# A change to a kernel

A Trainium2 kernel in raw Bass for eight cores. Each change is traced through the code before it is run; then its result is given, and at the end why.

## The inputs

From the reference program:

~~~python
kernel_name = 'mk_decoder_postln_d2_seqx_r8_5637a0'
~~~

The reference program's inputs, by name, type and shape, before any split over the cores:

~~~text
x: float32 [32, 64, 128]
ctx_1024: float32 [32, 64, 128]
mask_BxS2_bf1: bool [32, 64]
L0_attn_Wq: float32 [128, 128]
L0_attn_bq: float32 [128]
L0_attn_Wk: float32 [128, 128]
L0_attn_bk: float32 [128]
L0_attn_Wv: float32 [128, 128]
L0_attn_bv: float32 [128]
L0_xattn_Wq: float32 [128, 128]
L0_xattn_bq: float32 [128]
L0_xattn_Wk: float32 [128, 128]
L0_xattn_bk: float32 [128]
L0_xattn_Wv: float32 [128, 128]
L0_xattn_bv: float32 [128]
L0_xattn_Wo: float32 [128, 128]
L0_xattn_bo: float32 [128]
L0_ffn_Wq: float32 [128, 128]
L0_ffn_bq: float32 [128]
L0_ffn_Wk: float32 [128, 128]
L0_ffn_bk: float32 [128]
L0_ffn_Wv: float32 [128, 128]
L0_ffn_bv: float32 [128]
L0_ffn_Wo: float32 [128, 128]
L0_ffn_bo: float32 [128]
L0_ffn_Wg: float32 [128, 8]
L0_ffn_bg: float32 [8]
L0_ffn_W1: float32 [8, 128, 512]
L0_ffn_b1: float32 [8, 512]
L0_ffn_W2: float32 [8, 512, 128]
L0_ffn_b2: float32 [8, 128]
L1_attn_w_qkv: float32 [128, 384]
L1_attn_b_qkv: float32 [384]
L1_attn_w_out: float32 [128, 128]
L1_attn_b_out: float32 [128]
L1_xattn_Wq: float32 [128, 128]
L1_xattn_bq: float32 [128]
L1_xattn_Wk: float32 [128, 128]
L1_xattn_bk: float32 [128]
L1_xattn_Wv: float32 [128, 128]
L1_xattn_bv: float32 [128]
L1_xattn_Wo: float32 [128, 128]
L1_xattn_bo: float32 [128]
L1_xattn_g0: float32 [128]
L1_xattn_b0: float32 [128]
L1_xattn_g1: float32 [128]
L1_xattn_b1: float32 [128]
L1_ffn_router_w: float32 [8, 128]
L1_ffn_w_gate: float32 [8, 256, 128]
L1_ffn_w_up: float32 [8, 256, 128]
L1_ffn_w_down: float32 [8, 128, 256]
~~~

## The kernel

This version passes the check below. Parts that the changes do not touch are left out, as marked.

~~~python
from contextlib import ExitStack
import concourse.bass as bass
from concourse import mybir
F32 = mybir.dt.float32
F16 = mybir.dt.float16
BF16 = mybir.dt.bfloat16
U8 = mybir.dt.uint8
ALU = mybir.AluOpType
ACT = mybir.ActivationFunctionType
AX = mybir.AxisListType.X
P = 128
D = 128
SEQ = 64
BATCH = 32
CORES = 8
CORE_SEQS = BATCH // CORES
TOKENS = CORE_SEQS * SEQ
TILES = TOKENS // P
PAIR = P // SEQ
HEADS = 16
HD = D // HEADS
GROUPS = 4
GH = HEADS // GROUPS
HALF = HEADS // 2 * SEQ
VW = HD + 1
E = 8
D0 = 512 // P
F1 = 256 // P
INNER = (D0, F1)
BANK = 512
RING = 4
HIDDEN = 6
Y_RING = (2, 4)
BIASES, BIASED = 8, 3
LAG = 4
EPS = 1e-5
MHA_SCALE = float(HD) ** -0.5
ONE_SCALE = float(D) ** -0.5
ROPE_SCALE = 0.125
MASKED = -1e8
ATT = [["0q", "0k", "0v", "row 0v"],
# ... lines 42 to 45 left out
def att_width(name):
    return E if "gate" in name else D
W_OF = {}
W_PARTS = [0]
for part in ATT:
    at = W_PARTS[-1]
# ... lines 52 to 55 left out
W_ATT = W_PARTS[-1]
# ... lines 57 to 61 left out
W_MIX = W_DN1 + E * F1 * D
LOAD, PART = 2048, 512
COLS = ["0q", "0k", "0q partner", "0k partner", "m0k", "m2k", "m0q", "1q", "1k", "m1q", "m1k", "m2q", "m0v", "m1v"]
C_OF = {name: n for n, name in enumerate(COLS)}
C_B1 = len(COLS)
N_COLS = C_B1 + E * D0
K_ID, K_ROPE, K_BLOCK, K_GROUP = 0, P, P + SEQ, P + SEQ + GH
K_SIGN = K_GROUP + GROUPS
K_IOTA = K_SIGN + 1
K_ROPE_Q = K_IOTA + E
N_CONST = K_ROPE_Q + SEQ
H_X, H_CONST = 0, TOKENS
H_COLS = H_CONST + N_CONST
N_HEAD = H_COLS + N_COLS
CLOCK = {"start": (5, 0), "x0T": (1, 1), "v0": (2, 2), "o0": (1, 1), "v2ctx": (3, 3), "xT": (1, 1), "q": (1, 1), "m0.o": (0, 2),
         "m1.o": (0, 2), "m2.o": (0, 6), "oT": (1, 1), "m0.w": (1, 5), "m1.w": (1, 5), "v1": (4, 1), "o1": (1, 1), "w1": (1, 1),
         "zT": (1, 1), "m2.w": (0, 4), "x6T": (1, 1), "y": (3, 3), "s": (4, 0), "att0": (0, 0), "m2.y": (5, 0), "lb": (6, 0)}
class Signal:
    def __init__(self, sem, steps, inc=1):
        self.sem, self.steps, self.inc, self.given = sem, list(steps), inc, 0
        self.value = {x: (n + 1) * inc for n, x in enumerate(self.steps)}
        assert len(self.value) == len(self.steps)
    def after(self, step):
        return self.sem, self.value[step]
    def done(self, step):
        assert self.steps[self.given] == step, (self.steps[self.given], step)
        self.given += 1
        return self.sem, self.inc
def tensor_steps():
    first = ["x0T", "qk0", "v0", "ctxT", "s0", "kctx", "pT0", "o0", "v2ctx"]
    heads = {m: [f"m{m}.xT", f"m{m}.q", f"m{m}.s0", f"m{m}.s1", f"m{m}.pT0", f"m{m}.pT1", f"m{m}.o", f"m{m}.oT", f"m{m}.w"]
             for m in range(3)}
    heads[1].insert(2, "m1.kv")
    heads[2].insert(2, "m2.qt")
    second = ["x2T", "qk1", "v1", "s1", "pT1", "o1", "w1", "zT", "g0", "gT", "gb"]
    return first + heads[0] + second + heads[1] + heads[2] + ["x6T", "g1"]
def q_by_scalar(m, i):
    return m == 1 or i == 1
def pt1_by_scalar(m, i):
    return m == 2 or i == 0
def scalar_steps(i):
    first = ["x0T", "ctxT", "p0", "k2", "pT0"]
    heads = {m: [f"m{m}.xT"] + [f"m{m}.q"] * q_by_scalar(m, i) + [f"m{m}.p0"] + ([f"m{m}.p1", f"m{m}.pt0"] if i else [f"m{m}.pt0", f"m{m}.p1"]) + [f"m{m}.pt1"] * pt1_by_scalar(m, i)
             + [f"m{m}.oT"] for m in range(3)}
    norm = {n: [f"{n}.ln", f"{n}.rstd"] for n in ("l0", "l1", "l2", "l3")}
    second = ["x2T", "q1", "p1", "pT1", "o1", "zT", "z16", "g0", "gT"]
    return (first + norm["l0"] + heads[0] + norm["l1"] + second + norm["l2"] + heads[1] + norm["l3"] + heads[2]
            + ["gelu", "x16", "x6T"])
def vector_steps(i):
    def norm(n, pool=False, affine=False):
        return [f"{n}.stats", f"{n}.var"] + [f"{n}.ve"] * pool + [f"{n}.a"] * affine + [n]
    first = ["q0", "k0", "v0", "nm0", "k0ctx", "vctx", "rec0", "y0"]
    heads = {m: [f"m{m}.q"] * (not q_by_scalar(m, i)) + ["m1.kbd", "m1.v"] * (m == 1) + ["m2.qt"] * (m == 2)
             + [f"m{m}.mx0", f"m{m}.sc0", f"m{m}.mx1", f"m{m}.sc1"] + [f"m{m}.pt1"] * (not pt1_by_scalar(m, i))
             + [f"m{m}.den", f"m{m}.o"] + ["m2.oq"] * (m == 2) for m in range(3)}
    second = ["k1", "v1", "xb", "nm1", "rec1", "z", "z16", "gnm", "grec", "gates0", "yx", "yb"]
    return (first + norm("l0") + ["v2ctx"] + heads[0] + norm("l1") + second + norm("l2") + heads[1] + norm("l3")
            + heads[2] + norm("la", True, True) + ["m2.shift", "m2.y"] + norm("lb", True, True) + norm("l4", True)
            + ["x16"] + norm("l5", True))
def pool_steps():
    return ["k0", "k2", "la", "lb", "l4", "l5"]
def build(nc, t):
    ctx = ExitStack()
    with ctx:
        def sb(name, shape, dt=F32):
            return ctx.enter_context(nc.sbuf_tensor(name, shape, dt))
        def sem(name):
            return ctx.enter_context(nc.semaphore(name))
        watt = sb("watt", [P, W_ATT])
# ... lines 131 to 133 left out
        b2 = sb("b2", [E, D])
# ... lines 135 to 141 left out
        kmask = sb("kmask", [P, TILES, P])
# ... lines 143 to 145 left out
        cs = sb("cs", [P, TILES, D])
        ys = sb("ys", [P, TILES, D])
        zs = sb("zs", [P, TILES, D])
        xT = sb("xT", [P, TILES, P])
        ctxT = sb("ctxT", [P, TILES, P])
        k0T = sb("k0T", [P, TILES, P])
# ... lines 152 to 160 left out
        p1 = sb("p1", [P, TILES, SEQ])
        p1T = sb("p1T", [SEQ, TILES, P])
# ... lines 163 to 168 left out
        stats = sb("stats", [P, TILES, 6])
        mv = sb("mv", [P, TILES, 2])
        ve = sb("ve", [P, TILES, 1])
        rstd = sb("rstd", [P, TILES, 1])
# ... lines 173 to 180 left out
        banks = {x: [ctx.enter_context(nc.psum_tensor(f"bank_{x}{i}", [P, BANK], F32)) for i in range(TILES)] for x in "abcx"}
        head_in, ctx_in = sem("head_in"), sem("ctx_in")
        watt_in = [sem(f"watt_in{n}") for n in range(len(W_PARTS) - 1)]
        mask_in, b2_in, stored = sem("mask_in"), sem("b2_in"), sem("stored")
        loads = [0, 2, 1, 3] + list(range(W_GA1 // LOAD, W_MIX // LOAD))
# ... lines 186 to 188 left out
        filled, rotated, masked, idle_filled = sem("filled"), sem("rotated"), sem("masked"), sem("idle_filled")
        wmix_lo = Signal(sem("wmix_lo"), parts)
        pe_did = [Signal(sem(f"tensor_did{i}"), tensor_steps()) for i in range(TILES)]
        act_did = [Signal(sem(f"scalar_did{i}"), scalar_steps(i)) for i in range(TILES)]
        dve_did = [Signal(sem(f"vector_did{i}"), vector_steps(i)) for i in range(TILES)]
# ... lines 194 to 211 left out
        def h32_after(c):
            return (h32_by_vector if c in h32_by_vector.value else h32_by_scalar).after(c)
        def lo_after(c):
            return (lo_by_v if c in lo_by_v.value else lo_by_pool).after(c)
        def used_after(c):
            f, n = c
            return h_used.after(c) if c in h_used.value else y_full.after((f, n // INNER[f]))
        def lockstep(chain):
            live = [chain(i) for i in range(TILES)]
            while live:
                live = [c for c in live if next(c, "ended") != "ended"]
        xs = head[:, H_X:H_X + TOKENS].rearrange("p (t d) -> p t d", t=TILES)
        kc = head[:, H_CONST:H_CONST + N_CONST]
        cols = head[:, H_COLS:H_COLS + N_COLS]
        def weight(name):
            return watt[:, W_OF[name]:W_OF[name] + att_width(name)]
        def parity(ap, u):
            return ap.rearrange("p (j u i) -> p u j i", u=2, i=HD)[:, u]
        def row(name):
            return weight("row " + name)
        def col(name):
            return cols[:, C_OF[name]:C_OF[name] + 1]
        def at_bank(x, i, a=0, n=P):
            return banks[x][i][:, a:a + n]
        def scores(i, hb):
            return banks["ab"[hb]][i][:].rearrange("p (h k) -> p h k", k=SEQ)
        def attended(i):
            return at_bank("b", i, 0, HEADS * VW).rearrange("p (h w) -> p h w", h=HEADS)
        def up_bank(n):
            return banks["ab"[n % 2]][n % RING // 2]
        def y_bank(f, e):
            n = e % Y_RING[f]
            return banks["x"][n][:, 0:TOKENS] if n < 2 else banks["c"][n - 2][:, TOKENS:2 * TOKENS]
        def by_seq(ap):
            return ap.rearrange("p (s k) -> p s k", s=PAIR)
        def blocks(ap):
            return ap.unsqueeze(1).broadcast_to([P, GH, P])
        block_mask = kc[:, K_BLOCK:K_BLOCK + GH].unsqueeze(2).broadcast_to([P, GH, P])
        group_mask = kc[:, K_GROUP:K_GROUP + GROUPS].unsqueeze(2).broadcast_to([P, GROUPS, P])
        @block.sync
        def _(sp):
            sp.dma_start(head[:], t["head"]).then_inc(head_in, 16)
            sp.dma_start(cs[:].rearrange("p t d -> p (t d)"), t["ctx"]).then_inc(ctx_in, 16)
            at = slice(W_PARTS[1], W_PARTS[2])
            sp.dma_start(watt[:, at], t["watt"][:, at]).then_inc(watt_in[1], 16)
            sp.dma_start(b2[:], t["b2"]).then_inc(b2_in, 16)
            for n in loads:
                if n == W_GA1 // LOAD:
                    sp.wait_ge(wmix_hi_in[loads[W_GA1 // LOAD - 1]], 16)
                sp.dma_start(wmix32[:, n * LOAD:(n + 1) * LOAD], t["wmix"][:, n * LOAD:(n + 1) * LOAD]).then_inc(wmix32_in[n], 16)
            for i in range(TILES):
                sp.wait_ge(*dve_did[i].after("l5"))
                sp.dma_start(t["out"][i * P:(i + 1) * P], xs[:, i]).then_inc(stored, 16)
            sp.wait_ge(stored, 16 * TILES)
        @block.tensor
        def _(pe):
            mm = nc.tensor.matmul
            def transpose(out, src, n=P):
                return nc.tensor.transpose(out, src, kc[0:n, K_ID:K_ID + n])
            def prod3(out, left, right, first=True, last=True, check=False):
                mm(out, left(0), right(0), start=first, stop=False, skip_group_check=check)
                mm(out, left(0), right(1), start=False, stop=False, skip_group_check=check)
                return mm(out, left(1), right(0), start=False, stop=last, skip_group_check=check)
            def keep_clock(step, i, x="a"):
                for _ in range(CLOCK[step][i]):
                    mm(banks[x][i][:], idle[:, 0:P], idle[:], start=True, stop=True)
            def project(out, name, src):
                return mm(out, weight(name), src, start=True, stop=True)
            def with_bias(out, name):
                mm(out, first_row[:], row(name), start=True, stop=False)
            def project_tokens(out, src, name):
                return mm(out, src, weight(name), start=True, stop=True)
            def values_of(out, name, src):
                for b in range(PAIR):
                    for u in range(2):
                        last = mm(out[64 * u:64 * u + 64, b * 64:(b + 1) * 64], src[:, b * SEQ:(b + 1) * SEQ], parity(weight(name), u),
                                  start=True, stop=True)
                return last
            def single(i, a):
                pe.wait_ge(*act_did[i].after("x2T" if a else "x0T"))
                if a == 0:
                    pe.wait_ge(rotated, 1)
                for n, (x, at) in enumerate((("x", P), ("c", 0))):
                    last = mm(at_bank(x, i, at), weight(f"1{'qk'[n]}") if a else rot[:, n * D:(n + 1) * D], xT[:, i], start=True, stop=True)
                last.then_inc(*pe_did[i].done(f"qk{a}"))
                for b in range(PAIR):
                    last = mm(at_bank("a", i, b * D)[0:SEQ], xT[:, i, b * SEQ:(b + 1) * SEQ], weight(f"{a}v"), start=True, stop=True)
                last.then_inc(*pe_did[i].done(f"v{a}"))
                if a == 0:
                    pe.wait_ge(ctx_in, 16)
                    transpose(at_bank("b", i), cs[:, i]).then_inc(*pe_did[i].done("ctxT"))
                yield
                if a:
                    pe.wait_ge(*act_did[i].after("q1"))
                pe.wait_ge(*dve_did[i].after(f"k{a}"))
                for b in range(PAIR):
                    at = slice(b * SEQ, (b + 1) * SEQ)
                    last = mm(at_bank("x", i, 3 * P, SEQ)[at], qT[:, i, at], kT[:, i, at], start=True, stop=True)
                last.then_inc(*pe_did[i].done(f"s{a}"))
                if a == 0:
                    pe.wait_ge(*act_did[i].after("ctxT"))
                    pe.wait_ge(watt_in[1], 16)
                    project(at_bank("b", i, P), "m0k", ctxT[:, i])
                    values_of(at_bank("b", i, 2 * P), "m0v", ctxT[:, i])
                    project(at_bank("c", i, P), "m2k", ctxT[:, i]).then_inc(*pe_did[i].done("kctx"))
                yield
                pe.wait_ge(*dve_did[i].after(f"v{a}"))
                keep_clock(f"v{a}", i)
                pe.wait_ge(*act_did[i].after(f"p{a}"))
                transpose(at_bank("a", i, 2 * P)[0:SEQ], p1[:, i]).then_inc(*pe_did[i].done(f"pT{a}"))
                yield
                pe.wait_ge(*act_did[i].after(f"pT{a}"))
                for b in range(PAIR):
                    at = slice(b * SEQ, (b + 1) * SEQ)
                    if a:
                        last = mm(at_bank("x", i)[:, at], v1[:, i, b], p1T[:, i, at], start=True, stop=True)
                    else:
                        last = mm(at_bank("x", i)[at], p1T[:, i, at], v1[:, i, b], start=True, stop=True)
                last.then_inc(*pe_did[i].done(f"o{a}"))
                keep_clock(f"o{a}", i)
                yield
                if a == 0:
                    pe.wait_ge(*act_did[i].after("k2"))
                    values_of(at_bank("c", i, 2 * P), "m2v", k2T[:, i]).then_inc(*pe_did[i].done("v2ctx"))
                    keep_clock("v2ctx", i)
                else:
# ... lines 338 to 341 left out
            def mha(i, m, normed):
                pe.wait_ge(*dve_did[i].after(normed))
                transpose(at_bank("x", i), xs[:, i]).then_inc(*pe_did[i].done(f"m{m}.xT"))
                keep_clock("xT", i)
                yield
                pe.wait_ge(*act_did[i].after(f"m{m}.xT"))
                project(at_bank("x", i, P), f"m{m}q", xT[:, i]).then_inc(*pe_did[i].done(f"m{m}.q"))
                if m == 1:
                    project(at_bank("c", i), "m1k", xT[:, i])
                    values_of(at_bank("c", i, P), "m1v", xT[:, i]).then_inc(*pe_did[i].done("m1.kv"))
                if m == 2:
                    mm(at_bank("c", i), xT[:, i], weight("m2q"), start=True, stop=True).then_inc(*pe_did[i].done("m2.qt"))
                keep_clock("q", i)
                if m == 0:
                    pe.wait_ge(masked, 4)
                    pe.wait_ge(*dve_did[i].after("vctx"))
                    for hb in range(2):
                        for b in range(PAIR):
                            at = slice(b * SEQ, (b + 1) * SEQ)
                            mm(banks["ab"[hb]][i][at, :], first_row16[:], amask[:, i, at].unsqueeze(1).broadcast_to([P, HEADS // 2, SEQ]),
                               start=True, stop=False, skip_group_check=True)
                yield
                pe.wait_ge(*(act_did if q_by_scalar(m, i) else dve_did)[i].after(f"m{m}.q"))
                pe.wait_ge(*(dve_did[i].after("m1.kbd") if m == 1 else pool_did[i].after(f"k{m}")))
                for g in range(GROUPS):
# ... lines 367 to 373 left out
                def transposed(hb):
                    pe.wait_ge(*act_did[i].after(f"m{m}.p{hb}"))
                    for j in range(4):
                        last = transpose(at_bank("ca"[hb], i, j * P), probs[:, i, hb, j * P:(j + 1) * P])
                    last.then_inc(*pe_did[i].done(f"m{m}.pT{hb}"))
                def attend(hb):
                    pe.wait_ge(*(dve_did if hb and not pt1_by_scalar(m, i) else act_did)[i].after(f"m{m}.pt{hb}"))
                    for j in range(4):
                        for b in range(PAIR):
                            last = mm(at_bank("b", i, (4 * hb + j) * 2 * VW, 2 * VW)[64 * b:64 * b + 64], pt[:, i, hb, j * P + b * SEQ:j * P + (b + 1) * SEQ],
                                      vpad[m][:, i, b, 4 * hb + j].rearrange("p u w -> p (u w)"), start=True, stop=True)
                    if hb == 1:
                        last.then_inc(*pe_did[i].done(f"m{m}.o"))
                        keep_clock(f"m{m}.o", i)
# ... lines 388 to 413 left out
            def before_mixture0(i):
                if i == 0:
                    pe.wait_ge(idle_filled, 1)
                    keep_clock("start", i)
                pe.wait_ge(head_in, 16)
                transpose(at_bank("x", i), xs[:, i]).then_inc(*pe_did[i].done("x0T"))
                keep_clock("x0T", i)
                pe.wait_ge(watt_in[0], 16)
                yield
                yield from single(i, 0)
                pe.wait_ge(filled, 3)
                pe.wait_ge(watt_in[2], 16)
                yield from mha(i, 0, "l0")
                pe.wait_ge(*dve_did[i].after("l1"))
                transpose(at_bank("x", i), xs[:, i]).then_inc(*pe_did[i].done("x2T"))
                keep_clock("xT", i)
                yield
                yield from single(i, 1)
                pe.wait_ge(*dve_did[i].after("z"))
                transpose(at_bank("x", i), zs[:, i]).then_inc(*pe_did[i].done("zT"))
                keep_clock("zT", i)
                yield
                pe.wait_ge(*act_did[i].after("zT"))
                with_bias(at_bank("c", i, P, E), "gate")
                mm(at_bank("c", i, P, E), xT[:, i], weight("gate 0"), start=False, stop=True).then_inc(*pe_did[i].done("g0"))
                yield
            def gate_biases(i):
                pe.wait_ge(*dve_did[i].after("gates0"))
                transpose(at_bank("c", i, 3 * P)[0:E], gates[:, 0, i]).then_inc(*pe_did[i].done("gT"))
                yield
            def add_gate_biases(i):
                pe.wait_ge(*act_did[i].after("gT"))
                pe.wait_ge(b2_in, 16)
                mm(at_bank("c", i), gatesT[:, i], b2[:], start=True, stop=True).then_inc(*pe_did[i].done("gb"))
                yield
            def before_mixture1(i):
                pe.wait_ge(watt_in[3], 16)
                yield from mha(i, 1, "l2")
                yield from mha(i, 2, "l3")
                if i == 0:
                    for step in ("m2.y", "lb"):
                        pe.wait_ge(*dve_did[i].after(step))
                        keep_clock(step, i)
                pe.wait_ge(*dve_did[i].after("l4"))
                transpose(at_bank("x", i), xs[:, i]).then_inc(*pe_did[i].done("x6T"))
                keep_clock("x6T", i)
                yield
            def gate_scores(i):
                pe.wait_ge(*act_did[i].after("x6T"))
                mm(at_bank("c", i, P, E), xT[:, i], weight("gate 1"), start=True, stop=True).then_inc(*pe_did[i].done("g1"))
                yield
            def mixture(f):
# ... lines 466 to 512 left out
        def _(act):
            go = nc.scalar.activation
            def copied(i, step, dst, src):
                act.wait_ge(*pe_did[i].after(step))
                go(dst, src, ACT.Copy).then_inc(*act_did[i].done(step))
            def norm(i, name):
                act.wait_ge(*dve_did[i].after(f"{name}.var"))
                go(ve[:, i], mv[:, i, 1:2], ACT.Ln, bias=eps[:]).then_inc(*act_did[i].done(f"{name}.ln"))
                act.wait_ge(*act_did[i].after(f"{name}.ln"))
                go(rstd[:, i], ve[:, i], ACT.Exp, scale=-0.5).then_inc(*act_did[i].done(f"{name}.rstd"))
                yield
            def softmax(i, a):
                act.wait_ge(*dve_did[i].after(f"nm{a}"))
                go(p1[:, i], at_bank("x", i, 3 * P, SEQ), ACT.Exp, bias=sm[:, i, 1:2],
                   accum_out=sm[:, i, 2:3]).then_inc(*act_did[i].done(f"p{a}"))
                yield
                if a == 0:
                    act.wait_ge(*pe_did[i].after("kctx"))
                    go(k2T[:, i], at_bank("c", i, P), ACT.Identity, bias=col("m2k")).then_inc(*act_did[i].done("k2"))
                copied(i, f"pT{a}", p1T[:, i], at_bank("a", i, 2 * P)[0:SEQ])
                yield
            def mha(i, m):
                copied(i, f"m{m}.xT", xT[:, i], at_bank("x", i))
                yield
                if q_by_scalar(m, i):
                    act.wait_ge(*pe_did[i].after(f"m{m}.q"))
                    for g in range(GROUPS):
                        at = slice(32 * g, 32 * g + 32)
                        last = go(qz[at, i, g], at_bank("x", i, P)[at], ACT.Identity, bias=col(f"m{m}q")[at])
                    last.then_inc(*act_did[i].done(f"m{m}.q"))
                yield
                def exp(hb):
                    act.wait_ge(*dve_did[i].after(f"m{m}.sc{hb}"))
                    go(probs[:, i, hb], probs[:, i, hb], ACT.Exp, scale=MHA_SCALE).then_inc(*act_did[i].done(f"m{m}.p{hb}"))
                exp(0)
                if i:
                    exp(1)
                    yield
                act.wait_ge(*pe_did[i].after(f"m{m}.pT0"))
                go(pt[:, i, 0], banks["c"][i][:], ACT.Copy).then_inc(*act_did[i].done(f"m{m}.pt0"))
                if i == 0:
                    exp(1)
                yield
                if pt1_by_scalar(m, i):
                    act.wait_ge(*pe_did[i].after(f"m{m}.pT1"))
                    go(pt[:, i, 1], banks["a"][i][:], ACT.Copy).then_inc(*act_did[i].done(f"m{m}.pt1"))
                    if m == 2 and i == TILES - 1:
                        nc.scalar.preload_act_table_set("gelu_and_others")
                    yield
                if m == 2 and i == 0:
                    yield
                if m < 2:
                    act.wait_ge(*pe_did[i].after(f"m{m}.oT"))
                    go(oT[:, i], at_bank("c", i), ACT.Identity, bias=col(f"m{m}v")).then_inc(*act_did[i].done(f"m{m}.oT"))
                    yield
                else:
                    copied(i, f"m{m}.oT", oT[:, i], at_bank("c", i))
            def before_mixture0(i):
                copied(i, "x0T", xT[:, i], at_bank("x", i))
                yield
                copied(i, "ctxT", ctxT[:, i], at_bank("b", i))
                yield
                yield from softmax(i, 0)
                act.wait_ge(filled, 3)
                yield from norm(i, "l0")
                yield from mha(i, 0)
                yield from norm(i, "l1")
                copied(i, "x2T", xT[:, i], at_bank("x", i))
                yield
                act.wait_ge(*pe_did[i].after("qk1"))
                act.wait_ge(rotated, 3)
                go(qT[:, i], at_bank("x", i, P), ACT.Identity, bias=col("1q"), scale=ONE_SCALE).then_inc(*act_did[i].done("q1"))
                yield
                yield from softmax(i, 1)
                copied(i, "o1", oT[:, i], at_bank("x", i))
                yield
                copied(i, "zT", xT[:, i], at_bank("x", i))
                go(x16[:, 0, 0, i * P:(i + 1) * P], at_bank("x", i), ACT.Copy).then_inc(*act_did[i].done("z16"))
                yield
                act.wait_ge(*dve_did[i].after("gnm"))
                go(ge[:, i], at_bank("c", i, P, E), ACT.Exp, bias=sm[:, i, 1:2], accum_out=sm[:, i, 2:3]).then_inc(*act_did[i].done("g0"))
                yield
            def gate_biases(i):
                copied(i, "gT", gatesT[:, i], at_bank("c", i, 3 * P)[0:E])
                yield
            def before_mixture1(i):
# ... lines 599 to 601 left out
                yield from mha(i, 2)
                act.wait_ge(*pe_did[i].after("m2.w"))
                go(ys[:, i], at_bank("x", i, 2 * P), ACT.Gelu).then_inc(*act_did[i].done("gelu"))
                if i == TILES - 1:
                    nc.scalar.preload_act_table_set("silu_and_others")
                yield
                act.wait_ge(*pe_did[i].after("x6T"))
                go(x16[:, 1, 0, i * P:(i + 1) * P], at_bank("x", i), ACT.Copy).then_inc(*act_did[i].done("x16"))
                yield
                act.wait_ge(*dve_did[i].after("x16"))
                copied(i, "x6T", xT[:, i], at_bank("x", i))
                yield
            def mixture0():
                for n in range(E * D0):
                    c = (0, n)
                    bias = cols[:, C_B1 + n:C_B1 + n + 1]
                    act.wait_ge(*up_full.after(c))
                    if n >= HIDDEN:
                        act.wait_ge(*used_after((0, n - HIDDEN)))
                    go(h16[:, n % HIDDEN, 0], up_bank(n)[:, 0:TOKENS], ACT.Relu, bias=bias).then_inc(*hi_done.done(c))
                    if c in h32_by_scalar.value:
                        if n >= HIDDEN:
                            act.wait_ge(*lo_after((0, n - HIDDEN)))
                        go(h32[:, n % HIDDEN], up_bank(n)[:, 0:TOKENS], ACT.Relu, bias=bias).then_inc(*h32_by_scalar.done(c))
                    if n == BIASES:
                        lockstep(gate_biases)
            def mixture1():
                for n in range(E * F1 + 1):
                    if n < E * F1:
                        c = (1, n)
                        act.wait_ge(*up_full.after(c))
                        if n >= HIDDEN:
                            act.wait_ge(*lo_after((1, n - HIDDEN)))
                        go(h32[:, n % HIDDEN], up_bank(n)[:, 0:TOKENS], ACT.Silu).then_inc(*silu_done.done(c))
                    if n == 4:
                        act.wait_ge(*gate_link.after(12))
                        go(gw[:, 2:4], gw[:, 0:2], ACT.Tanh, scale=0.5).then_inc(gate_tanh, 1)
                    if n >= 1:
                        c = (1, n - 1)
                        act.wait_ge(*h32_by_vector.after(c))
                        if n - 1 >= HIDDEN:
                            act.wait_ge(*used_after((1, n - 1 - HIDDEN)))
                        go(h16[:, (n - 1) % HIDDEN, 0], h32[:, (n - 1) % HIDDEN], ACT.Copy).then_inc(*hi_done.done(c))
            def weights(n):
                at = slice(W_PARTS[n], W_PARTS[n + 1])
                act.dma_start(watt[:, at], t["watt"][:, at]).then_inc(watt_in[n], 16)
            weights(0)
            nc.scalar.preload_act_table_set("natural_log_exp_and_others")
            act.dma_start(kmask8[:], t["mask"]).then_inc(mask_in, 16)
            weights(2)
            weights(3)
            act.wait_ge(head_in, 16)
            lockstep(before_mixture0)
            mixture0()
            lockstep(before_mixture1)
            mixture1()
        @block.vector
        def _(dve):
            v = nc.vector
            tt, stt = v.tensor_tensor, v.scalar_tensor_tensor
            def norm_stats(i, name, src):
                v.bn_stats(stats[:, i], src).then_inc(*dve_did[i].done(f"{name}.stats"))
                dve.wait_ge(*dve_did[i].after(f"{name}.stats"))
                v.bn_aggr(mv[:, i], stats[:, i]).then_inc(*dve_did[i].done(f"{name}.var"))
            def norm(i, name, src, pool=False, gain=None, shift=None, dst=None):
                dst = xs[:, i] if dst is None else dst
                norm_stats(i, name, src)
                if pool:
                    dve.wait_ge(*dve_did[i].after(f"{name}.var"))
                    v.tensor_scalar(ve[:, i], mv[:, i, 1:2], EPS, None, ALU.add).then_inc(*dve_did[i].done(f"{name}.ve"))
                if gain is not None:
                    dve.wait_ge(*dve_did[i].after(f"{name}.var"))
                    stt(zs[:, i], src, mv[:, i, 0:1], gain, ALU.subtract, ALU.mult).then_inc(*dve_did[i].done(f"{name}.a"))
                yield
                dve.wait_ge(*(pool_did[i].after(name) if pool else act_did[i].after(f"{name}.rstd")))
                if gain is None:
                    last = v.tensor_scalar(dst, src, mv[:, i, 0:1], rstd[:, i], ALU.subtract, ALU.mult)
                else:
                    dve.wait_ge(*dve_did[i].after(f"{name}.a"))
                    last = stt(dst, zs[:, i], rstd[:, i], shift, ALU.mult, ALU.add)
                last.then_inc(*dve_did[i].done(name))
                yield
            def place_values(i, m, src, step):
                for u in range(2):
                    at = slice(64 * u, 64 * u + 64)
                    last = v.tensor_copy(vpad[m][at, i, :, :, u, 0:HD], src[at].rearrange("p (b j d) -> p b j d", b=PAIR, d=HD))
                last.then_inc(*dve_did[i].done(step))
            def single(i, a):
                dve.wait_ge(*pe_did[i].after(f"qk{a}"))
                if a == 0:
                    for n, (x, dst) in enumerate((("q", qT), ("k", kT))):
                        rope = kc[:, (K_ROPE_Q, K_ROPE)[n]:(K_ROPE_Q, K_ROPE)[n] + SEQ].unsqueeze(1).broadcast_to([P, PAIR, SEQ])
                        stt(by_seq(dst[:, i]), by_seq(at_bank("xc"[n], i, (P, 0)[n])), col(f"0{x}"), rope, ALU.add, ALU.mult).then_inc(*dve_did[i].done(f"{x}0"))
                else:
                    v.tensor_scalar(kT[:, i], at_bank("c", i), col("1k"), None, ALU.add).then_inc(*dve_did[i].done("k1"))
                dve.wait_ge(*pe_did[i].after(f"v{a}"))
                tt(v1[:, i], at_bank("a", i, 0, PAIR * D)[0:SEQ].rearrange("p (b d) -> p b d", b=PAIR), row(f"{a}v")[0:SEQ].unsqueeze(1).broadcast_to([SEQ, PAIR, D]),
                   ALU.add).then_inc(*dve_did[i].done(f"v{a}"))
                if a:
                    tt(zs[:, i], xs[:, i], row("1o"), ALU.add).then_inc(*dve_did[i].done("xb"))
                yield
                dve.wait_ge(*pe_did[i].after(f"s{a}"))
                v.reduce_max(sm[:, i, 1:2], at_bank("x", i, 3 * P, SEQ), AX, negate=True).then_inc(*dve_did[i].done(f"nm{a}"))
                yield
                if a == 0:
                    if i == 0:
                        mask()
                    yield from context(i)
                dve.wait_ge(*act_did[i].after(f"p{a}"))
                v.reciprocal(sm[:, i, 3:4], sm[:, i, 2:3]).then_inc(*dve_did[i].done(f"rec{a}"))
                dve.wait_ge(*dve_did[i].after(f"rec{a}"))
                yield
            def mask():
                seqs = (lambda ap: ap.rearrange("p t (s k) -> p (t s) k", s=PAIR))
                dve.wait_ge(mask_in, 16)
                v.tensor_copy(kmask[:].rearrange("p t k -> p (t k)"), kmask8[:]).then_inc(masked, 1)
                dve.wait_ge(masked, 1)
                v.reduce_max(seq_any[:], seqs(kmask[:]), AX).then_inc(masked, 1)
                dve.wait_ge(masked, 2)
                tt(seqs(ctx_low[:]), seqs(kmask[:]), seq_any[:].unsqueeze(2).broadcast_to([P, TILES * PAIR, SEQ]), ALU.subtract).then_inc(masked, 1)
                dve.wait_ge(masked, 3)
                v.tensor_scalar(amask[:], ctx_low[:], -MASKED / MHA_SCALE, None, ALU.mult).then_inc(masked, 1)
            def context(i):
                dve.wait_ge(masked, 4)
                dve.wait_ge(*pe_did[i].after("kctx"))
                stt(k0T[:, i], at_bank("b", i, P), col("m0k"), kmask[:, i], ALU.add, ALU.mult).then_inc(*dve_did[i].done("k0ctx"))
                dve.wait_ge(filled, 3)
                place_values(i, 0, at_bank("b", i, 2 * P), "vctx")
                yield
            def mha(i, m):
                if not q_by_scalar(m, i):
                    dve.wait_ge(*pe_did[i].after(f"m{m}.q"))
                    stt(qz[:, i], blocks(at_bank("x", i, P)), col(f"m{m}q"), group_mask, ALU.add, ALU.mult).then_inc(*dve_did[i].done(f"m{m}.q"))
                if m == 1:
                    dve.wait_ge(*pe_did[i].after("m1.kv"))
                    stt(kbd[1][:, i], blocks(at_bank("c", i)), col("m1k"), block_mask, ALU.add, ALU.mult).then_inc(*dve_did[i].done("m1.kbd"))
                    place_values(i, 1, at_bank("c", i, P), "m1.v")
                if m == 2:
                    dve.wait_ge(*pe_did[i].after("m2.qt"))
                    dve.wait_ge(rotated, 4)
                    tt(qt[:, i], at_bank("c", i), row("m2q"), ALU.add).then_inc(*dve_did[i].done("m2.qt"))
                yield
                for hb in range(2):
                    dve.wait_ge(*pe_did[i].after(f"m{m}.s{hb}"))
                    v.reduce_max(mx[:, i, hb], scores(i, hb), AX).then_inc(*dve_did[i].done(f"m{m}.mx{hb}"))
                    dve.wait_ge(*dve_did[i].after(f"m{m}.mx{hb}"))
                    tt(probs[:, i, hb].rearrange("p (h k) -> p h k", k=SEQ), scores(i, hb),
                       mx[:, i, hb].unsqueeze(2).broadcast_to([P, HEADS // 2, SEQ]), ALU.subtract).then_inc(*dve_did[i].done(f"m{m}.sc{hb}"))
                yield
                if not pt1_by_scalar(m, i):
                    dve.wait_ge(*pe_did[i].after(f"m{m}.pT1"))
                    v.tensor_copy(pt[:, i, 1], banks["a"][i][:]).then_inc(*dve_did[i].done(f"m{m}.pt1"))
                if i or m < 2:
                    yield
                dve.wait_ge(*pe_did[i].after(f"m{m}.o"))
                v.reciprocal(rden[:, i], attended(i)[:, :, HD]).then_inc(*dve_did[i].done(f"m{m}.den"))
                dve.wait_ge(*dve_did[i].after(f"m{m}.den"))
                tt(os_[:, i], attended(i)[:, :, 0:HD], rden[:, i].unsqueeze(2).broadcast_to([P, HEADS, HD]), ALU.mult).then_inc(*dve_did[i].done(f"m{m}.o"))
                yield
            def residual(i, m, name):
                dve.wait_ge(*pe_did[i].after(f"m{m}.w"))
                yield from norm(i, name, at_bank("x", i, 2 * P))
            def before_mixture0(i):
                yield from single(i, 0)
                dve.wait_ge(*pe_did[i].after("o0"))
                stt(at_bank("x", i, 2 * P), at_bank("x", i), sm[:, i, 3:4], xs[:, i], ALU.mult, ALU.add).then_inc(*dve_did[i].done("y0"))
                dve.wait_ge(*dve_did[i].after("y0"))
                yield from norm(i, "l0", at_bank("x", i, 2 * P))
                dve.wait_ge(*pe_did[i].after("v2ctx"))
                place_values(i, 2, at_bank("c", i, 2 * P), "v2ctx")
                yield from mha(i, 0)
                yield from residual(i, 0, "l1")
                yield from single(i, 1)
                dve.wait_ge(*pe_did[i].after("w1"))
                dve.wait_ge(*dve_did[i].after("xb"))
                stt(zs[:, i], at_bank("c", i), sm[:, i, 3:4], zs[:, i], ALU.mult, ALU.add).then_inc(*dve_did[i].done("z"))
                yield
                dve.wait_ge(*act_did[i].after("z16"))
                at = slice(i * P, (i + 1) * P)
                tt(x16[:, 0, 1, at], at_bank("x", i), x16[:, 0, 0, at], ALU.subtract).then_inc(*dve_did[i].done("z16"))
                yield
                dve.wait_ge(*pe_did[i].after("g0"))
                v.reduce_max(sm[:, i, 1:2], at_bank("c", i, P, E), AX, negate=True).then_inc(*dve_did[i].done("gnm"))
                yield
            def gates0(i):
                dve.wait_ge(*act_did[i].after("g0"))
                v.reciprocal(sm[:, i, 3:4], sm[:, i, 2:3]).then_inc(*dve_did[i].done("grec"))
                dve.wait_ge(*dve_did[i].after("grec"))
                v.tensor_scalar(gates[:, 0, i], ge[:, i], sm[:, i, 3:4], None, ALU.mult).then_inc(*dve_did[i].done("gates0"))
                yield
            def residuals(i):
                tt(ys[:, i], zs[:, i], xs[:, i], ALU.add).then_inc(*dve_did[i].done("yx"))
                yield
            def add_biases(i):
                dve.wait_ge(*pe_did[i].after("gb"))
                dve.wait_ge(*y_read.after((0, BIASED - 1)))
                tt(ys[:, i], ys[:, i], at_bank("c", i), ALU.add).then_inc(*dve_did[i].done("yb"))
                yield
            def weigh(f, e):
# ... lines 801 to 817 left out
            def mixture0():
                inner = D0
                for n in range(E * D0 + LAG):
                    c = (0, n)
                    if n == 3:
                        lockstep(residuals)
                    if c in h32_by_vector.value:
                        bias = cols[:, C_B1 + n:C_B1 + n + 1]
                        dve.wait_ge(*hi_done.after(c))
                        if n >= HIDDEN:
                            dve.wait_ge(*lo_after((0, n - HIDDEN)))
                        v.tensor_scalar(h32[:, n % HIDDEN], up_bank(n)[:, 0:TOKENS], bias, 0.0, ALU.add, ALU.max).then_inc(*h32_by_vector.done(c))
                    if c in lo_by_v.value:
                        dve.wait_ge(*hi_done.after(c))
                        dve.wait_ge(*h32_after(c))
                        tt(h16[:, n % HIDDEN, 1], h32[:, n % HIDDEN], h16[:, n % HIDDEN, 0], ALU.subtract).then_inc(*lo_by_v.done(c))
                    if n >= LAG and (n - LAG) % inner == inner - 1:
                        weigh(0, (n - LAG) // inner)
                        if (n - LAG) // inner == BIASED - 1:
                            lockstep(add_biases)
            def gates1():
# ... lines 839 to 842 left out
                def spread(ap):
                    return ap.unsqueeze(2).broadcast_to([P, TILES, E])
                def first_of(vals, top, c, onehot, n):
                    tt(onehot, vals, spread(top), ALU.is_equal).then_inc(*gate_link.done(n))
                    dve.wait_ge(*gate_link.after(n))
                    stt(tmp, onehot, -float(E), iota, ALU.mult, ALU.add).then_inc(*gate_link.done(n + 1))
                    dve.wait_ge(*gate_link.after(n + 1))
                    yield
# ... lines 851 to 944 left out
            def leave(i):
                dve.wait_ge(*y_read.after((1, E - 1)))
                yield from norm(i, "l5", ys[:, i], pool=True)
# ... lines 948 to 966 left out
            def split(n):
                at = slice(n * PART, (n + 1) * PART)
                pool.wait_ge(wmix32_in[n * PART // LOAD], 16)
                pool.wait_ge(wmix_hi_in[n * PART // LOAD], 16)
                g.tensor_tensor(wmix[:, 1, at], wmix32[:, at], wmix[:, 0, at], ALU.subtract).then_inc(*wmix_lo.done(n))
            def key_blocks(i, m):
                pool.wait_ge(*(act_did[i].after("k2") if m else dve_did[i].after("k0ctx")))
                g.tensor_tensor(kbd[m][:, i], blocks((k2T if m else k0T)[:, i]), block_mask, ALU.mult).then_inc(*pool_did[i].done(f"k{m}"))
            def power(i, name):
                pool.wait_ge(*dve_did[i].after(f"{name}.ve"))
                g.tensor_tensor(rstd[:, i], ve[:, i], half[:], ALU.pow).then_inc(*pool_did[i].done(name))
            def lo(f, n):
                c = (f, n)
                pool.wait_ge(*hi_done.after(c))
                pool.wait_ge(*h32_after(c))
                g.tensor_tensor(h16[:, n % HIDDEN, 1], h32[:, n % HIDDEN], h16[:, n % HIDDEN, 0], ALU.subtract).then_inc(*lo_by_pool.done(c))
            def load_hi(n):
                pool.dma_start(wmix[:, 0, n * LOAD:(n + 1) * LOAD], t["wmix"][:, n * LOAD:(n + 1) * LOAD]).then_inc(wmix_hi_in[n], 16)
# ... lines 985 to 1047 left out
    def att(name):
        return np.broadcast_to(bias[name[4:]][None], (P, att_width(name))) if name.startswith("row ") else proj[name]
    watt = np.concatenate([att(name) for part in ATT for name in part], axis=1)
# ... lines 1051 to 1073 left out
    def by_tile(a):
        return a.reshape(TILES, P, D).transpose(1, 0, 2).reshape(P, TOKENS)
# ... lines 1076 to 1081 left out
def kernel(**inputs):
    import numpy as np
    import concourse.bacc as bacc
    from concourse.bass_utils import run_bass_kernel_spmd
    nc = bacc.Bacc("TRN2", target_bir_lowering=False, num_devices=CORES)
    cores = [{"in_" + name: np.ascontiguousarray(a) for name, a in core.items()} for core in _arrays(inputs)]
    t = {name[3:]: nc.dram_tensor(name, a.shape, mybir.dt.from_np(a.dtype), kind="ExternalInput").ap() for name, a in cores[0].items()}
    t["out"] = nc.dram_tensor("out", (TOKENS, D), F32, kind="ExternalOutput").ap()
    build(nc, t)
    r = run_bass_kernel_spmd(nc, cores, core_ids=list(range(CORES)))
    return np.concatenate([core["out"].reshape(CORE_SEQS, SEQ, D) for core in r.results], axis=0)
~~~

## The check

Each version is built for the chip and then run in the instruction-level simulator with its race detector on. The run must end, and the outputs must be finite and agree with the reference within bounds. A version can fail by a data race, a semaphore race, a deadlock, NaN or inf, wrong values, a read of memory that it has not written, or a refusal by the build. The simulator fills memory that was never written with NaN and refuses most reads of bytes that still belong to an earlier tile. The race detector takes semaphore waits and drains, with what follows from them, as order. Queue order serves between TensorE's matmuls and transposes, except in the row-tile case below; on another engine it does not order a compute instruction's write after an earlier compute instruction's read, whatever the distance. It also counts as data races, when nothing orders them, two engines on one PSUM bank and 32-partition quadrant, reads included; two matmuls from different row tiles of one tiling mode into one bank and quadrant; and two Pool instructions in which different Q7 cores both read or both write the same 16 partitions, the cores being counted from each operand's start partition. A wait on an engine's compute instruction covers its earlier compute instructions. Most reads of SBUF or PSUM bytes last written under another tensor's name are refused, padding included.

## Change 1, to the kernel above

~~~diff
--- before.py
+++ after.py
@@ -73,7 +73,7 @@
 H_X, H_CONST = 0, TOKENS
 H_COLS = H_CONST + N_CONST
 N_HEAD = H_COLS + N_COLS
-CLOCK = {"start": (5, 0), "x0T": (1, 1), "v0": (2, 2), "o0": (1, 1), "v2ctx": (3, 3), "xT": (1, 1), "q": (1, 1), "m0.o": (0, 2),
+CLOCK = {"start": (5, 0), "x0T": (1, 1), "v0": (2, 2), "o0": (0, 1), "v2ctx": (3, 3), "xT": (1, 1), "q": (1, 1), "m0.o": (0, 2),
          "m1.o": (0, 2), "m2.o": (0, 6), "oT": (1, 1), "m0.w": (1, 5), "m1.w": (1, 5), "v1": (4, 1), "o1": (1, 1), "w1": (1, 1),
          "zT": (1, 1), "m2.w": (0, 4), "x6T": (1, 1), "y": (3, 3), "s": (4, 0), "att0": (0, 0), "m2.y": (5, 0), "lb": (6, 0)}
 class Signal:
@@ -88,7 +88,7 @@
         self.given += 1
         return self.sem, self.inc
 def tensor_steps():
-    first = ["x0T", "qk0", "v0", "ctxT", "s0", "kctx", "pT0", "o0", "v2ctx"]
+    first = ["x0T", "qk0", "v0", "s0", "ctxT", "pT0", "kctx", "o0", "v2ctx"]
     heads = {m: [f"m{m}.xT", f"m{m}.q", f"m{m}.s0", f"m{m}.s1", f"m{m}.pT0", f"m{m}.pT1", f"m{m}.o", f"m{m}.oT", f"m{m}.w"]
              for m in range(3)}
     heads[1].insert(2, "m1.kv")
@@ -100,7 +100,7 @@
 def pt1_by_scalar(m, i):
     return m == 2 or i == 0
 def scalar_steps(i):
-    first = ["x0T", "ctxT", "p0", "k2", "pT0"]
+    first = ["x0T", "p0", "ctxT", "pT0", "k2"]
     heads = {m: [f"m{m}.xT"] + [f"m{m}.q"] * q_by_scalar(m, i) + [f"m{m}.p0"] + ([f"m{m}.p1", f"m{m}.pt0"] if i else [f"m{m}.pt0", f"m{m}.p1"]) + [f"m{m}.pt1"] * pt1_by_scalar(m, i)
              + [f"m{m}.oT"] for m in range(3)}
     norm = {n: [f"{n}.ln", f"{n}.rstd"] for n in ("l0", "l1", "l2", "l3")}
@@ -110,12 +110,12 @@
 def vector_steps(i):
     def norm(n, pool=False, affine=False):
         return [f"{n}.stats", f"{n}.var"] + [f"{n}.ve"] * pool + [f"{n}.a"] * affine + [n]
-    first = ["q0", "k0", "v0", "nm0", "k0ctx", "vctx", "rec0", "y0"]
+    first = ["q0", "k0", "v0", "nm0", "rec0", "y0", "l0.stats", "l0.var", "k0ctx", "l0", "vctx"]
     heads = {m: [f"m{m}.q"] * (not q_by_scalar(m, i)) + ["m1.kbd", "m1.v"] * (m == 1) + ["m2.qt"] * (m == 2)
              + [f"m{m}.mx0", f"m{m}.sc0", f"m{m}.mx1", f"m{m}.sc1"] + [f"m{m}.pt1"] * (not pt1_by_scalar(m, i))
              + [f"m{m}.den", f"m{m}.o"] + ["m2.oq"] * (m == 2) for m in range(3)}
     second = ["k1", "v1", "xb", "nm1", "rec1", "z", "z16", "gnm", "grec", "gates0", "yx", "yb"]
-    return (first + norm("l0") + ["v2ctx"] + heads[0] + norm("l1") + second + norm("l2") + heads[1] + norm("l3")
+    return (first + ["v2ctx"] + heads[0] + norm("l1") + second + norm("l2") + heads[1] + norm("l3")
             + heads[2] + norm("la", True, True) + ["m2.shift", "m2.y"] + norm("lb", True, True) + norm("l4", True)
             + ["x16"] + norm("l5", True))
 def pool_steps():
@@ -252,10 +252,15 @@
         def _(sp):
             sp.dma_start(head[:], t["head"]).then_inc(head_in, 16)
             sp.dma_start(cs[:].rearrange("p t d -> p (t d)"), t["ctx"]).then_inc(ctx_in, 16)
-            at = slice(W_PARTS[1], W_PARTS[2])
-            sp.dma_start(watt[:, at], t["watt"][:, at]).then_inc(watt_in[1], 16)
-            sp.dma_start(b2[:], t["b2"]).then_inc(b2_in, 16)
+            sp.wait_ge(head_in, 16)
+            for n in (1, 2):
+                at = slice(W_PARTS[n], W_PARTS[n + 1])
+                sp.dma_start(watt[:, at], t["watt"][:, at]).then_inc(watt_in[n], 16)
             for n in loads:
+                if n == loads[2]:
+                    at = slice(W_PARTS[3], W_PARTS[4])
+                    sp.dma_start(watt[:, at], t["watt"][:, at]).then_inc(watt_in[3], 16)
+                    sp.dma_start(b2[:], t["b2"]).then_inc(b2_in, 16)
                 if n == W_GA1 // LOAD:
                     sp.wait_ge(wmix_hi_in[loads[W_GA1 // LOAD - 1]], 16)
                 sp.dma_start(wmix32[:, n * LOAD:(n + 1) * LOAD], t["wmix"][:, n * LOAD:(n + 1) * LOAD]).then_inc(wmix32_in[n], 16)
@@ -294,12 +299,11 @@
                 for n, (x, at) in enumerate((("x", P), ("c", 0))):
                     last = mm(at_bank(x, i, at), weight(f"1{'qk'[n]}") if a else rot[:, n * D:(n + 1) * D], xT[:, i], start=True, stop=True)
                 last.then_inc(*pe_did[i].done(f"qk{a}"))
+                if a == 0:
+                    yield
                 for b in range(PAIR):
                     last = mm(at_bank("a", i, b * D)[0:SEQ], xT[:, i, b * SEQ:(b + 1) * SEQ], weight(f"{a}v"), start=True, stop=True)
                 last.then_inc(*pe_did[i].done(f"v{a}"))
-                if a == 0:
-                    pe.wait_ge(ctx_in, 16)
-                    transpose(at_bank("b", i), cs[:, i]).then_inc(*pe_did[i].done("ctxT"))
                 yield
                 if a:
                     pe.wait_ge(*act_did[i].after("q1"))
@@ -308,18 +312,21 @@
                     at = slice(b * SEQ, (b + 1) * SEQ)
                     last = mm(at_bank("x", i, 3 * P, SEQ)[at], qT[:, i, at], kT[:, i, at], start=True, stop=True)
                 last.then_inc(*pe_did[i].done(f"s{a}"))
+                yield
+                if a == 0:
+                    pe.wait_ge(ctx_in, 16)
+                    transpose(at_bank("b", i), cs[:, i]).then_inc(*pe_did[i].done("ctxT"))
+                pe.wait_ge(*dve_did[i].after(f"v{a}"))
+                keep_clock(f"v{a}", i)
+                pe.wait_ge(*act_did[i].after(f"p{a}"))
+                transpose(at_bank("a", i, 2 * P)[0:SEQ], p1[:, i]).then_inc(*pe_did[i].done(f"pT{a}"))
+                yield
                 if a == 0:
                     pe.wait_ge(*act_did[i].after("ctxT"))
                     pe.wait_ge(watt_in[1], 16)
                     project(at_bank("b", i, P), "m0k", ctxT[:, i])
-                    values_of(at_bank("b", i, 2 * P), "m0v", ctxT[:, i])
+                    values_of(at_bank("c", i, 3 * P), "m0v", ctxT[:, i])
                     project(at_bank("c", i, P), "m2k", ctxT[:, i]).then_inc(*pe_did[i].done("kctx"))
-                yield
-                pe.wait_ge(*dve_did[i].after(f"v{a}"))
-                keep_clock(f"v{a}", i)
-                pe.wait_ge(*act_did[i].after(f"p{a}"))
-                transpose(at_bank("a", i, 2 * P)[0:SEQ], p1[:, i]).then_inc(*pe_did[i].done(f"pT{a}"))
-                yield
                 pe.wait_ge(*act_did[i].after(f"pT{a}"))
                 for b in range(PAIR):
                     at = slice(b * SEQ, (b + 1) * SEQ)
@@ -354,7 +361,7 @@
                 keep_clock("q", i)
                 if m == 0:
                     pe.wait_ge(masked, 4)
-                    pe.wait_ge(*dve_did[i].after("vctx"))
+                    pe.wait_ge(*dve_did[i].after("k0ctx"))
                     for hb in range(2):
                         for b in range(PAIR):
                             at = slice(b * SEQ, (b + 1) * SEQ)
@@ -527,10 +534,13 @@
                    accum_out=sm[:, i, 2:3]).then_inc(*act_did[i].done(f"p{a}"))
                 yield
                 if a == 0:
+                    copied(i, "ctxT", ctxT[:, i], at_bank("b", i))
+                copied(i, f"pT{a}", p1T[:, i], at_bank("a", i, 2 * P)[0:SEQ])
+                yield
+                if a == 0:
                     act.wait_ge(*pe_did[i].after("kctx"))
                     go(k2T[:, i], at_bank("c", i, P), ACT.Identity, bias=col("m2k")).then_inc(*act_did[i].done("k2"))
-                copied(i, f"pT{a}", p1T[:, i], at_bank("a", i, 2 * P)[0:SEQ])
-                yield
+                    yield
             def mha(i, m):
                 copied(i, f"m{m}.xT", xT[:, i], at_bank("x", i))
                 yield
@@ -569,8 +579,6 @@
                     copied(i, f"m{m}.oT", oT[:, i], at_bank("c", i))
             def before_mixture0(i):
                 copied(i, "x0T", xT[:, i], at_bank("x", i))
-                yield
-                copied(i, "ctxT", ctxT[:, i], at_bank("b", i))
                 yield
                 yield from softmax(i, 0)
                 act.wait_ge(filled, 3)
@@ -642,14 +650,9 @@
                         if n - 1 >= HIDDEN:
                             act.wait_ge(*used_after((1, n - 1 - HIDDEN)))
                         go(h16[:, (n - 1) % HIDDEN, 0], h32[:, (n - 1) % HIDDEN], ACT.Copy).then_inc(*hi_done.done(c))
-            def weights(n):
-                at = slice(W_PARTS[n], W_PARTS[n + 1])
-                act.dma_start(watt[:, at], t["watt"][:, at]).then_inc(watt_in[n], 16)
-            weights(0)
+            act.dma_start(watt[:, 0:W_PARTS[1]], t["watt"][:, 0:W_PARTS[1]]).then_inc(watt_in[0], 16)
             nc.scalar.preload_act_table_set("natural_log_exp_and_others")
             act.dma_start(kmask8[:], t["mask"]).then_inc(mask_in, 16)
-            weights(2)
-            weights(3)
             act.wait_ge(head_in, 16)
             lockstep(before_mixture0)
             mixture0()
@@ -694,6 +697,8 @@
                         stt(by_seq(dst[:, i]), by_seq(at_bank("xc"[n], i, (P, 0)[n])), col(f"0{x}"), rope, ALU.add, ALU.mult).then_inc(*dve_did[i].done(f"{x}0"))
                 else:
                     v.tensor_scalar(kT[:, i], at_bank("c", i), col("1k"), None, ALU.add).then_inc(*dve_did[i].done("k1"))
+                if a == 0:
+                    yield
                 dve.wait_ge(*pe_did[i].after(f"v{a}"))
                 tt(v1[:, i], at_bank("a", i, 0, PAIR * D)[0:SEQ].rearrange("p (b d) -> p b d", b=PAIR), row(f"{a}v")[0:SEQ].unsqueeze(1).broadcast_to([SEQ, PAIR, D]),
                    ALU.add).then_inc(*dve_did[i].done(f"v{a}"))
@@ -706,11 +711,11 @@
                 if a == 0:
                     if i == 0:
                         mask()
-                    yield from context(i)
                 dve.wait_ge(*act_did[i].after(f"p{a}"))
                 v.reciprocal(sm[:, i, 3:4], sm[:, i, 2:3]).then_inc(*dve_did[i].done(f"rec{a}"))
                 dve.wait_ge(*dve_did[i].after(f"rec{a}"))
-                yield
+                if a:
+                    yield
             def mask():
                 seqs = (lambda ap: ap.rearrange("p t (s k) -> p (t s) k", s=PAIR))
                 dve.wait_ge(mask_in, 16)
@@ -721,13 +726,6 @@
                 tt(seqs(ctx_low[:]), seqs(kmask[:]), seq_any[:].unsqueeze(2).broadcast_to([P, TILES * PAIR, SEQ]), ALU.subtract).then_inc(masked, 1)
                 dve.wait_ge(masked, 3)
                 v.tensor_scalar(amask[:], ctx_low[:], -MASKED / MHA_SCALE, None, ALU.mult).then_inc(masked, 1)
-            def context(i):
-                dve.wait_ge(masked, 4)
-                dve.wait_ge(*pe_did[i].after("kctx"))
-                stt(k0T[:, i], at_bank("b", i, P), col("m0k"), kmask[:, i], ALU.add, ALU.mult).then_inc(*dve_did[i].done("k0ctx"))
-                dve.wait_ge(filled, 3)
-                place_values(i, 0, at_bank("b", i, 2 * P), "vctx")
-                yield
             def mha(i, m):
                 if not q_by_scalar(m, i):
                     dve.wait_ge(*pe_did[i].after(f"m{m}.q"))
@@ -766,8 +764,17 @@
                 dve.wait_ge(*pe_did[i].after("o0"))
                 stt(at_bank("x", i, 2 * P), at_bank("x", i), sm[:, i, 3:4], xs[:, i], ALU.mult, ALU.add).then_inc(*dve_did[i].done("y0"))
                 dve.wait_ge(*dve_did[i].after("y0"))
-                yield from norm(i, "l0", at_bank("x", i, 2 * P))
+                norm_stats(i, "l0", at_bank("x", i, 2 * P))
+                yield
+                dve.wait_ge(masked, 4)
+                dve.wait_ge(*pe_did[i].after("kctx"))
+                stt(k0T[:, i], at_bank("b", i, P), col("m0k"), kmask[:, i], ALU.add, ALU.mult).then_inc(*dve_did[i].done("k0ctx"))
+                dve.wait_ge(*act_did[i].after("l0.rstd"))
+                v.tensor_scalar(xs[:, i], at_bank("x", i, 2 * P), mv[:, i, 0:1], rstd[:, i], ALU.subtract, ALU.mult).then_inc(*dve_did[i].done("l0"))
+                yield
+                dve.wait_ge(filled, 3)
                 dve.wait_ge(*pe_did[i].after("v2ctx"))
+                place_values(i, 0, at_bank("c", i, 3 * P), "vctx")
                 place_values(i, 2, at_bank("c", i, 2 * P), "v2ctx")
                 yield from mha(i, 0)
                 yield from residual(i, 0, "l1")
~~~

### Trace

1. The hunks in order.
- `CLOCK["o0"]`: tile 0 issues no filler matmul into bank a after o0.
- `tensor_steps`, `scalar_steps`, `vector_steps`: reordered first parts, which set the semaphore values of `pe_did`, `act_did`, `dve_did`.
- Sync: waits `head_in`, loads watt parts 1 and 2, then part 3 and b2 before load `loads[2]`.
- TensorE `single`: a yield after qk0; ctxT moves behind s0; kctx moves behind pT0; m0v moves from bank b columns 256:384 to bank c columns 384:512.
- TensorE `mha`: for m=0 the wait on `vctx` becomes one on `k0ctx`.
- ScalarE: ctxT copied after p0; k2 after pT0; only part 0 of watt is loaded on its queue.
- VectorE: yield after k0; `context` removed; l0 written out with k0ctx inside it; vctx placed beside v2ctx.

2. Do the step lists match the emitted order? TensorE with a=0: x0T, qk0, v0, s0, ctxT, pT0, kctx, o0, v2ctx, equal to the list. With a=1: qk1, v1, s1, pT1, o1; the yield after s1 stood there before as well. ScalarE: x0T, p0, ctxT, pT0, k2, then l0.ln, l0.rstd. VectorE: q0, k0, v0, nm0, rec0, y0, l0.stats, l0.var, k0ctx, l0, vctx, v2ctx. `norm("l0")` left the return expression and its three names sit in `first`. No `done` assertion fires.

3. Loads. Parts 0 to 3 each get one DMA and one increment of 16 on their own semaphore, and b2 likewise. `loads` begins `[0, 2, 1, 3]`, so `n == loads[2]` is met once, at n=1, before the wait at `W_GA1 // LOAD`. The added `sp.wait_ge(head_in, 16)` waits only for the first DMA on that queue. Nothing these loads need comes from a later consumer, and neither a missing load nor a semaphore shared by two loads appears.

4. Deadlock: rounds of `lockstep`, tile 0 then tile 1. TensorE: T1 x0T, T2 qk0, T3 v0, T4 s0, T5 ctxT+pT0, T6 kctx+o0, T7 v2ctx and onward. VectorE: V1 q0,k0; V2 v0; V3 nm0; V4 mask, rec0, y0, stats, var; V5 k0ctx, l0; V6 vctx, v2ctx, then the start of `mha`. ScalarE: S1 x0T; S2 p0; S3 ctxT, pT0; S4 k2; S5 l0.ln, l0.rstd.
V4 tile 0 blocks on o0(0) before V4 tile 1 starts. Does o0(0) need anything from V4 tile 1? It needs T5 of both tiles, hence p0 of both, hence nm0 of both, which V3 has finished; and S3 tile 0. It does not.
V4 tile 1 needs o0(1): T6 tile 1, from S3 tile 1. Free.

5. Next rounds. V5 tile 0 waits for l0.rstd(0), in S5 tile 0, after k2(1) in S4, which needs kctx(1) from T6. Tile 1 of V4 is already past. V5 tile 1 needs rstd(1), whose var(1) is from V4. T7 waits for k2, from S4, and its continuation for l0(i), from V5. If T7 runs straight into `m0.xT` (whether a yield lies between is in left-out lines), l0(0) needs only T6 and S5, so it still closes. V6 tile 0 then waits for v2ctx(0) and, since tile 0's q is VectorE's, for m0.q(0). That needs the m0.xT copy after l0, plus T7 tile 1 with l0(1) from V5. TensorE's later `masked` 4 and `k0ctx` come from V4 and V5. No cycle among printed lines; the Pool loop order is left out, but k0 asks only for k0ctx and k2 for act k2, both produced without waiting for Pool's k0 or k2.

6. Bank x. ScalarE reads x0T; qk0 waits for that. q0 reads x; s0 waits for k0, which covers q0. nm0 reads after s0, p0 after nm0; o0 writes columns 0:128 after `act ... pT0`, later than p0 on ScalarE. y0 waits for o0, stats waits for y0, l0 waits for rstd, and the next write, m0.xT, waits for l0. All ordered.

7. Bank b. ctxT is written at T5; ScalarE copies it; TensorE waits `act ... ctxT` before writing m0k into 128:256. k0ctx waits for kctx. The next TensorE write is the amask matmul in `mha`, after the wait on `k0ctx`. With m0v gone from bank b, no vctx read remains there, so the weaker wait covers every reader of b.

8. Bank c, which now holds m0v. k is in 0:128, and k0 read it before s0. kctx writes 384:512 and 128:256; ScalarE's k2 reads 128:256 after kctx; v2ctx writes 256:384 after `act ... k2`. Could vctx meet the k2 read or the v2ctx write? Its line is preceded by `dve.wait_ge(*pe_did[i].after("v2ctx"))`, behind both. Does the `start=True` of m2k or v2ctx erase m0v? By the Trainium skill's PSUM page a first matmul clears status bits over the bank and not data; each of these groups is a single start-and-stop matmul, so m0v survives.
The next printed write of c is the m0 transpose for hb=0. It waits for `act m0.p0`, which waited for `m0.sc0`, later than vctx and v2ctx on VectorE. Ordered.

9. Bank a. v0 data is read by VectorE; `keep_clock("v0")` and pT0 follow the wait on v0. The o0 filler (tile 1) and v2ctx filler follow the wait on act pT0, so ScalarE's read is over. Dropping tile 0's filler removes an access and no wait.

10. The removed wait on vctx also guarded `vpad[0]`. Does `attend` read it unordered? `attend(0)` waits for `m0.pt0` on ScalarE, after TensorE's m0.pT0, after m0.p0, after VectorE's m0.sc0. A wait on an engine's compute instruction covers its earlier compute instructions, so the vctx writes are included. `dve.wait_ge(filled, 3)` still precedes both `place_values`.

11. SBUF same-engine hazards. l0 overwrites xs, read by y0: `after("y0")` was waited on. rec0 to y0 has its wait on rec0. mv and rstd in l0 are covered by the rstd wait, itself after var. k0ctx reads kmask after `masked` 4 and writes a buffer not reused. v1 reaches o0 through the v0 wait in T5; qT and kT reach s0 through k0. xT is rewritten only after TensorE's m0.xT, later than v0. p1T has its wait before o0.

12. Operands. `at_bank("c", i, 3 * P)` spans columns 384:512, inside 512; `values_of` writes its 64-partition halves, with K=128 and so no different row tile. VectorE takes one PSUM tensor each in k0ctx and l0. No new memory is allocated.

13. Weighing. No fault follows from the printed lines. The riskiest new access is vctx reading bank c columns 384:512 after two other engines' uses of that bank; the v2ctx wait closes it, and the m0.sc0 chain protects both that bank and `vpad[0]`. The forecast is a pass, with what remains lying in left-out Pool and mixture lines.

Verdict before the run: it passes the check (chance of passing: 90 in 100).

### Result

The version passed the check. It also gave the right result on a Trainium2 chip.

## Why change 1 passed

A near version failed with a data race:

~~~text
PsumBankConflict: PSUM bank conflict (core 0): DVE READ(bank_c0) and the earlier PE WRITE(bank_c0) both use PSUM bank 4, partitions 0-31, and nothing orders them: the earlier instruction is PE instruction #49 and engine DVE is only synchronized with PE instructions through #45.
Prior Instruction I-146 :  PE Matmult out=[dt.float32@bank_c0_set+320:[[512, 64], [1, 64]]] in=[dt.float32@watt_set+896:[[3992, 128], [16, 8], [1, 8]], dt.float32@k2T_set+64:[[256, 128], [1, 64]]] start_tensor_calc=True stop_tensor_calc=True tile_size=(128, 64) tile_position=(0, 0) 
[cut]
~~~

From that version to this one:

~~~diff
--- before.py
+++ after.py
@@ -774,6 +774,6 @@
                 yield
                 dve.wait_ge(filled, 3)
+                dve.wait_ge(*pe_did[i].after("v2ctx"))
                 place_values(i, 0, at_bank("c", i, 3 * P), "vctx")
-                dve.wait_ge(*pe_did[i].after("v2ctx"))
                 place_values(i, 2, at_bank("c", i, 2 * P), "v2ctx")
                 yield from mha(i, 0)
~~~

The change puts the m0 values in bank c: `values_of(at_bank("c", i, 3 * P), "m0v", ctxT[:, i])`. VectorE reads them in `place_values(i, 0, at_bank("c", i, 3 * P), "vctx")`, while TensorE still has the four m2v matmuls to write to that bank, in columns 256:384. The columns differ, but the bank and the quadrants are the same. The Trainium skill's PSUM page and the check both forbid two engines there at once, at any address.

The line that keeps them apart is `dve.wait_ge(*pe_did[i].after("v2ctx"))`, placed before both `place_values` calls. It covers the m2v matmuls, and ScalarE's k2 read too, because TensorE waits for `k2` before v2ctx.

In the near version that wait stood between the two calls. Its run stopped on a DVE read of `bank_c0` against a PE write, PE instruction #49, with DVE synchronized with PE only through #45. The named matmul reads `k2T_set+64` and writes `bank_c0_set+320`, inside columns 256:384, so it is one of the four m2v matmuls. The read has no printed id; it is one of the two vctx copies, the only DVE reads of that bank that moving the wait guards anew.

The trace in hindsight. The deciding step is 8: it asks whether vctx can meet the v2ctx write and closes it with the wait that the near version had one line too late. Steps 4 and 5 set out the rounds by hand and leave TensorE's continuation after v2ctx, whose lines are left out, and the Pool order open; the passing run settles that this version neither deadlocks nor races there. Step 8's next write of bank c and step 10's `attend` rest on printed lines.

To carry over. When a matmul result moves to another PSUM bank, list every other access to that bank by 32-partition quadrant, whatever the columns, and check that the reader's wait stands before its first read and covers every other engine's access there, reads included, that is not itself held behind the reader.
